# Expert FFN units of the macaron kernel: hidden layer computed in transposed layout, with the chosen expert's first weight staged by the Scalar engine

A Trainium2 kernel in raw Bass, reviewed for correctness before it was run.

## The reference

~~~python
import numpy as np
import jax
import jax.numpy as jnp
def _softmax(x, axis=-1):
    return jax.nn.softmax(x, axis=axis)
def _gelu(x):
    return jax.nn.gelu(x, approximate=True)
def _silu(x):
    return jax.nn.silu(x)
def _sigmoid(x):
    return jax.nn.sigmoid(x)
def _layernorm(x, axis=-1, eps=1e-05):
    m = jnp.mean(x, axis=axis, keepdims=True)
    v = jnp.var(x, axis=axis, keepdims=True)
    return (x - m) / jnp.sqrt(v + eps)
def _scatter_add(tgt, idx, src, axis=0):
    return tgt.at[idx].add(src)
def _segment_sum(src, seg, n):
    return jax.ops.segment_sum(src, seg, n)
kernel_name = 'mk_macaron_d1_jaxref_r8_150ebf'
def setup_inputs(seed: int=0):
    np.random.seed(seed)
    _w = jnp.asarray
    def _L0_attn_setup():
        import jax, jax.numpy as jnp
        import numpy as np
        B, S, E = (2, 512, 128)
        H = 16
        W = 32
        def _chunk3(x):
            prev = jnp.pad(x[:, :-1], ((0, 0), (1, 0), (0, 0), (0, 0), (0, 0)))
            nxt = jnp.pad(x[:, 1:], ((0, 0), (0, 1), (0, 0), (0, 0), (0, 0)))
            return jnp.stack([prev, x, nxt], axis=-1)
        key = jax.random.key(seed)
        ks = jax.random.split(key, 4)
        hs = jax.random.normal(ks[0], (B, S, E), jnp.float32)
        def lin(k):
            kw, kb = jax.random.split(k)
            return (jax.random.normal(kw, (E, E), jnp.float32) * 0.02, jax.random.normal(kb, (E,), jnp.float32) * 0.02)
        Wq, bq = lin(ks[1])
        Wk, bk = lin(ks[2])
        Wv, bv = lin(ks[3])
        return {'hidden_states': hs, 'Wq': Wq, 'bq': bq, 'Wk': Wk, 'bk': bk, 'Wv': Wv, 'bv': bv}
    _L0_attn_in = _L0_attn_setup()
    def _L0_ffn_setup():
        import jax, jax.numpy as jnp
        import numpy as np
        D_MODEL = 128
        N_EXPERTS = 8
        TOP_K = 2
        HIDDEN = 4 * D_MODEL
        key = jax.random.key(seed)
        ks = jax.random.split(key, 6)
        B, S = (2, 256)
        x = jax.random.normal(ks[0], (B, S, D_MODEL), dtype=jnp.float32)
        shared_w1 = jax.random.normal(ks[1], (HIDDEN, D_MODEL), dtype=jnp.float32) * 0.02
        shared_w2 = jax.random.normal(ks[2], (D_MODEL, HIDDEN), dtype=jnp.float32) * 0.02
        experts_w1 = jax.random.normal(ks[3], (N_EXPERTS, HIDDEN, D_MODEL), dtype=jnp.float32) * 0.02
        experts_w2 = jax.random.normal(ks[4], (N_EXPERTS, D_MODEL, HIDDEN), dtype=jnp.float32) * 0.02
        gate_w = jax.random.normal(ks[5], (N_EXPERTS, D_MODEL), dtype=jnp.float32) * 0.02
        return {'x': x, 'shared_w1': shared_w1, 'shared_w2': shared_w2, 'experts_w1': experts_w1, 'experts_w2': experts_w2, 'gate_w': gate_w}
    _L0_ffn_in = _L0_ffn_setup()
    _d = {'L0_attn_hidden_states': _L0_attn_in['hidden_states'], 'L0_attn_Wq': _L0_attn_in['Wq'], 'L0_attn_bq': _L0_attn_in['bq'], 'L0_attn_Wk': _L0_attn_in['Wk'], 'L0_attn_bk': _L0_attn_in['bk'], 'L0_attn_Wv': _L0_attn_in['Wv'], 'L0_attn_bv': _L0_attn_in['bv'], 'L0_ffn_shared_w1': _L0_ffn_in['shared_w1'], 'L0_ffn_shared_w2': _L0_ffn_in['shared_w2'], 'L0_ffn_experts_w1': _L0_ffn_in['experts_w1'], 'L0_ffn_experts_w2': _L0_ffn_in['experts_w2'], 'L0_ffn_gate_w': _L0_ffn_in['gate_w']}
    _x0 = _d['L0_attn_hidden_states']
    _d['L0_attn_hidden_states'] = jax.random.normal(jax.random.fold_in(jax.random.key(seed), 1), (2, 1024, 128), dtype=_x0.dtype)
    del _x0
    return _d
def reference(L0_attn_hidden_states, L0_attn_Wq, L0_attn_bq, L0_attn_Wk, L0_attn_bk, L0_attn_Wv, L0_attn_bv, L0_ffn_shared_w1, L0_ffn_shared_w2, L0_ffn_experts_w1, L0_ffn_experts_w2, L0_ffn_gate_w):
    def _L0_attn_ref(hidden_states, Wq, bq, Wk, bk, Wv, bv):
        import jax, jax.numpy as jnp
        import numpy as np
        B, S, E = (2, 512, 128)
        H = 16
        W = 32
        def _chunk3(x):
            prev = jnp.pad(x[:, :-1], ((0, 0), (1, 0), (0, 0), (0, 0), (0, 0)))
            nxt = jnp.pad(x[:, 1:], ((0, 0), (0, 1), (0, 0), (0, 0), (0, 0)))
            return jnp.stack([prev, x, nxt], axis=-1)
        b, s, e = hidden_states.shape
        h, w = (H, W)
        d = e // h
        nc = s // w
        q = (hidden_states @ Wq.T + bq) * (1.0 / np.sqrt(d))
        k = hidden_states @ Wk.T + bk
        v = hidden_states @ Wv.T + bv
        q = q.reshape(b, s, h, d)
        k = k.reshape(b, s, h, d)
        v = v.reshape(b, s, h, d)
        cq = q.reshape(b, nc, w, h, d)
        ck3 = _chunk3(k.reshape(b, nc, w, h, d))
        scores = jnp.einsum('bcxhd,bcyhde->bcxhey', cq, ck3).reshape(b, s, h, 3 * w)
        ii = jnp.arange(w)[:, None]
        cc = jnp.arange(w + 1)[None, :]
        beg_mask = cc < w - ii
        end_mask = cc >= w - ii
        neg_inf = jnp.array(-jnp.inf, scores.dtype)
        beg = jnp.where(beg_mask[None, :, None, :], neg_inf, scores[:, :w, :, :w + 1])
        scores = scores.at[:, :w, :, :w + 1].set(beg)
        end = jnp.where(end_mask[None, :, None, :], neg_inf, scores[:, s - w:, :, 3 * w - (w + 1):])
        scores = scores.at[:, s - w:, :, 3 * w - (w + 1):].set(end)
        probs = jax.nn.softmax(scores.astype(jnp.float32), axis=-1).astype(hidden_states.dtype)
        cp = probs.reshape(b, nc, w, h, 3, w)
        cv3 = _chunk3(v.reshape(b, nc, w, h, d))
        attn = jnp.einsum('bcwhpd,bcdhep->bcwhe', cp, cv3).reshape(b, s, h, d)
        return attn.reshape(b, s, e)
    def _L0_ffn_ref(x, shared_w1, shared_w2, experts_w1, experts_w2, gate_w):
        import jax, jax.numpy as jnp
        import numpy as np
        D_MODEL = 128
        N_EXPERTS = 8
        TOP_K = 2
        HIDDEN = 4 * D_MODEL
        B, S, D = x.shape
        T = B * S
        x_flat = x.reshape(T, D)
        shared = jnp.einsum('td,dh->th', x_flat, shared_w1.T)
        shared = jnp.einsum('th,hd->td', jax.nn.silu(shared), shared_w2.T)
        gate_logits = x_flat @ gate_w.T
        top_k_gates, top_k_idx = jax.lax.top_k(gate_logits, TOP_K)
        top_k_gates = jax.nn.softmax(top_k_gates, axis=1)
        gates = jnp.zeros((T, N_EXPERTS), dtype=x.dtype)
        gates = gates.at[jnp.arange(T)[:, None], top_k_idx].set(top_k_gates)
        h = jnp.einsum('td,ehd->teh', x_flat, experts_w1)
        expert_out = jnp.einsum('teh,edh->ted', jax.nn.silu(h), experts_w2)
        selected = jnp.einsum('ted,te->td', expert_out, gates)
        return (shared + selected).reshape(B, S, D)
    x = L0_attn_hidden_states
    x = x + 0.5 * _L0_ffn_ref(_layernorm(x, axis=-1), L0_ffn_shared_w1, L0_ffn_shared_w2, L0_ffn_experts_w1, L0_ffn_experts_w2, L0_ffn_gate_w)
    x = x + _L0_attn_ref(_layernorm(x, axis=-1), L0_attn_Wq, L0_attn_bq, L0_attn_Wk, L0_attn_bk, L0_attn_Wv, L0_attn_bv)
    x = x + 0.5 * _L0_ffn_ref(_layernorm(x, axis=-1), L0_ffn_shared_w1, L0_ffn_shared_w2, L0_ffn_experts_w1, L0_ffn_experts_w2, L0_ffn_gate_w)
    return x
_drawn_inputs = setup_inputs
def setup_inputs(seed=0):
    import zlib
    import numpy as np
    out = dict(_drawn_inputs(seed))
    spreads = {}
    factors = {'L0_attn_Wq': 8.0,
     'L0_attn_bq': 26.34,
     'L0_attn_Wk': 8.0,
     'L0_attn_bk': 64.0,
     'L0_attn_bv': 2.703}
    for name, (base, spread) in spreads.items():
        noise = np.random.default_rng([zlib.crc32(name.encode()), seed]).standard_normal(out[name].shape)
        drawn = base * np.exp(spread * noise) if base else spread * noise
        out[name] = jnp.asarray(drawn.astype(out[name].dtype))
    for name, factor in factors.items():
        out[name] = (out[name] * factor).astype(out[name].dtype)
    return out
~~~

## The kernel before

This version passed the check below.

Parts that the change does not touch are left out, as marked.

~~~python
import numpy as np
import concourse.bass as bass
from concourse import mybir
from contextlib import ExitStack
P = 128
B, S, D = 2, 1024, 128
HID, NEXP = 512, 8
SHARED = NEXP
TILES = S // P
KCH = HID // P
SLOT_TILES = (2 * S + NEXP * (P - 1)) // P
ROUTED = B * SLOT_TILES
UNITS = B * TILES + ROUTED
ROUTED0 = [B * TILES, 0]
SHARED0 = [0, ROUTED]
SHARED_BEFORE = [B * TILES, B * TILES]
HEADS, HD, W = 16, 8, 32
CHUNKS = S // W
CPB = P // W
HG = 4
KEYS = 3 * W
VG = W + 1
EPS = 1e-5
MASKED = -1.0e30
_WIDTHS = [("ident", P), ("tri", P), ("ones", P), ("sel", W), ("rep", P), ("beg", KEYS), ("end", KEYS),
           ("qmask", HG), ("gmask", HG), ("dmask", HG), ("rank", NEXP), ("cum", NEXP * NEXP), ("tile_no", SLOT_TILES),
           ("neg_half", TILES)]
CONST = {}
# ... lines 29 to 32 left out
NCONST = _at
def shape_constants():
# ... lines 35 to 51 left out
    put("rank", np.tile(NEXP - np.arange(NEXP), (P, 1)))
    put("cum", np.tile((np.arange(NEXP)[None, :] <= np.arange(NEXP)[:, None]).ravel(), (P, 1)))
    put("tile_no", np.tile(np.arange(SLOT_TILES), (P, 1)))
    put("neg_half", np.full((P, TILES), -0.5))
    return c
def macaron_kernel(nc, x_in, consts, w1t, w2t, gate_wt, wqt, wkt, wvt, bqk, bv_rows, out):
    f32, bf16, i32 = mybir.dt.float32, mybir.dt.bfloat16, mybir.dt.int32
    ALU, ACT, AX = mybir.AluOpType, mybir.ActivationFunctionType, mybir.AxisListType
    ctx = ExitStack()
    with ctx:
        def sb(name, shape, dt=f32):
            return ctx.enter_context(nc.sbuf_tensor(name, shape, dt))
        def sem(name):
            return ctx.enter_context(nc.semaphore(name))
        rows = [nc.dram_tensor(f"expert_rows{b}", (SLOT_TILES * P, D), f32).ap() for b in range(B)]
        yrows = [nc.dram_tensor(f"expert_out{b}", (SLOT_TILES * P, D), f32).ap() for b in range(B)]
        vpad = [nc.dram_tensor(f"v_padded{b}", (S + 2 * W, HG * VG), f32).ap() for b in range(B)]
# ... lines 69 to 95 left out
        rden = sb("rden", [P, TILES])
        gate = sb("gate", [P, B, 2, TILES])
        count = sb("count", [P, NEXP], i32)
        ntile = sb("ntile", [P, NEXP])
# ... lines 100 to 102 left out
        slot = sb("slot", [P, TILES, NEXP])
        slot2 = sb("slot2", [P, 2, TILES, NEXP])
        slotf = sb("slotf", [P, 2, TILES])
        slot_i = sb("slot_i", [P, B, 2, TILES], i32)
        passed = sb("passed", [1, SLOT_TILES, NEXP])
        tile_ef = sb("tile_ef", [1, SLOT_TILES])
        tile_e = sb("tile_e", [1, ROUTED], i32)
        xrow = sb("xrow", [P, 4, D])
        xt = sb("xt", [P, 2, P])
        th = sb("th", [P, 2, HID])
        act = sb("act", [P, 2, HID])
        act_t = sb("act_t", [P, 2, KCH * P])
        yall = sb("yall", [P, ROUTED, D])
        got = sb("got", [P, 2, TILES, D])
        kt = sb("kt", [P, B, HG, S + 2 * W])
        bkg = sb("bkg", [P, HG])
        vsb = sb("vsb", [P, TILES, HG, VG])
        vend = sb("vend", [W, HG, VG])
        vwin = sb("vwin", [KEYS, B, CHUNKS, HG * VG])
        qbd = sb("qbd", [P, 2, P * HG])
        mx = sb("mx", [P, 2, CPB])
# ... lines 124 to 126 left out
        HALF = HG // 2 * CPB
# ... lines 128 to 130 left out
        ps = ctx.enter_context(nc.psum_tensor("ps", [P, 8, 512], f32))
        H_BANK = S_BANK = 0
        TURN_BANK, ROW_BANK, Y_BANK, O_BANK = 2, 3, 4, 4
        Q_BANK = PICK_BANK = 6
        PICK_AT = P
        SIDE_RUN, SIDE_ATTN = (6, 7), (3, 7)
        const_in, w_shared_in, w_in, qkv_in, zeroed = (sem(n) for n in ("const_in", "w_shared_in", "w_in", "qkv_in", "zeroed"))
        x_arrived = [sem(f"x_arrived{b}") for b in range(B)]
        zero_set, preset, bf_ready = sem("zero_set"), sem("preset"), sem("bf_ready")
        dve_step = sem("dve_step")
        vare_ready, rstd_ready, xn_ready = sem("vare_ready"), sem("rstd_ready"), sem("xn_ready")
        half_turned, half_copied = sem("half_turned"), sem("half_copied")
        logits_ready, chosen_ready, pos_ready = sem("logits_ready"), sem("chosen_ready"), sem("pos_ready")
        gap_ready, egap_ready, route_ready = sem("gap_ready"), sem("egap_ready"), sem("route_ready")
        scattered = [sem(f"scattered{b}") for b in range(B)]
        row_in = [sem(f"row_in{i}") for i in range(4)]
        xt_turned, xt_ready, h_ready, th_ready, act_ready = (sem(n) for n in ("xt_turned", "xt_ready", "h_ready", "th_ready", "act_ready"))
        act_turned, act_t_ready, y_ready, y_copied = (sem(n) for n in ("act_turned", "act_t_ready", "y_ready", "y_copied"))
        y_stored = [sem(f"y_stored{b}") for b in range(B)]
        gathered = [sem(f"gathered{t}") for t in range(TILES)]
        k_proj, k_ready, v_proj, v_ready, v_stored, vwin_in = (sem(n) for n in ("k_proj", "k_ready", "v_proj", "v_ready", "v_stored", "vwin_in"))
        q_proj, q_ready, s_ready, mx_ready, cen_ready, prob_ready = (sem(n) for n in ("q_proj", "q_ready", "s_ready", "mx_ready", "cen_ready", "prob_ready"))
        prob_turned, prob_t_ready, o_ready, omix_ready, sel_ready, x2_ready = (sem(n) for n in ("prob_turned", "prob_t_ready", "o_ready", "omix_ready", "sel_ready", "x2_ready"))
        rsum_ready, rmask_ready, bkg_ready = sem("rsum_ready"), sem("rmask_ready"), sem("bkg_ready")
        combined, stored = sem("combined"), sem("stored")
        GROUPS = [(lo, min(lo + 4, SLOT_TILES)) for lo in range(0, SLOT_TILES, 4)]
        V_PAD = 2 * B
        AU = TILES * HG
        R0B0, R0B1, A_B0, A_B1, R1B0, R1B1 = range(6)
        def routed(r, i):
            return ROUTED0[r] <= i < ROUTED0[r] + ROUTED
        def unit_no(r, i):
            return r * UNITS + i
        def routed_no(r, i):
            return r * ROUTED + (i - ROUTED0[r])
        block = ctx.enter_context(nc.Block())
        @block.sync
        def _(sp):
            sp.dma_start(x[:, 0:TILES], x_in[0].rearrange("(t p) d -> p t d", p=P)).then_inc(x_arrived[0], 16)
            sp.dma_start(w1[:, SHARED], w1t[:, SHARED]).then_inc(w_shared_in, 16)
            sp.dma_start(w2[:, SHARED], w2t[:, SHARED]).then_inc(w_shared_in, 16)
            sp.dma_start(x[:, TILES:], x_in[1].rearrange("(t p) d -> p t d", p=P)).then_inc(x_arrived[1], 16)
            sp.dma_start(w1[:, 0:NEXP], w1t[:, 0:NEXP]).then_inc(w_in, 16)
            sp.dma_start(w2[:, 0:NEXP], w2t[:, 0:NEXP]).then_inc(w_in, 16)
            for dst, src in ((wq, wqt), (wk, wkt), (wv, wvt), (bias, bqk), (bv, bv_rows)):
                sp.dma_start(dst[:, :], src).then_inc(qkv_in, 16)
# ... lines 177 to 180 left out
            def load_rows(r, b, lo, n):
                for j in range(n):
# ... lines 183 to 185 left out
                    k = no % 4 if isinstance(lo, int) else (r * ROUTED + b * SLOT_TILES + j) % 4
                    sp.dma_start(xrow[:, k], rows[b][bass.ds((lo + j) * P, P), :]).then_inc(row_in[k], 16)
            def store_y(r, b, lo, n):
                sp.wait_ge(y_copied, lo + (unit_no(r, ROUTED0[r]) + b * SLOT_TILES + n))
                sp.dma_start(yrows[b][bass.ds(lo * P, n * P), :].rearrange("(t p) d -> p t d", p=P),
                             yall[:, bass.ds(lo + b * SLOT_TILES, n), :]).then_inc(y_stored[b], 16)
            def last_stores(r, b, groups):
                for lo, hi in groups:
# ... lines 194 to 224 left out
            for b in range(B):
                for h in range(2):
                    lo, n = h * TILES // 2, TILES // 2
                    sp.wait_ge(y_copied, unit_no(1, SHARED0[1]) + b * TILES + lo + n)
                    sp.dma_start(out[b, lo * P:(lo + n) * P].rearrange("(t p) d -> p t d", p=P),
                                 x[:, b * TILES + lo:b * TILES + lo + n]).then_inc(stored, 16)
            sp.wait_ge(stored, 16 * 2 * B)
        @block.gpsimd
        def _(pool):
# ... lines 234 to 242 left out
            def scatter(f, b):
                pool.wait_ge(route_ready, f * B + b + 1)
                if f == 0:
                    pool.wait_ge(zeroed, 16 * B)
                for t in range(TILES):
                    for k in range(2):
                        pool.indirect_dma_start(
                            out=rows[b], out_offset=bass.IndirectOffsetOnAxis(ap=slot_i[:, b, k, t:t + 1], axis=0),
                            in_=xn[:, b * TILES + t, :], in_offset=None).then_inc(scattered[b], 16)
            def gather(f, b):
                if f * B + b:
                    pool.wait_ge(combined, (f * B + b) * TILES)
                pool.wait_ge(y_stored[b], 16 * len(GROUPS) * (f + 1))
                for t in range(TILES):
                    for k in range(2):
                        pool.indirect_dma_start(
                            out=got[:, k, t, :], out_offset=None, in_=yrows[b],
                            in_offset=bass.IndirectOffsetOnAxis(ap=slot_i[:, b, k, t:t + 1], axis=0)).then_inc(gathered[t], 16)
            norm(R0B0)
            pool.memset(vsb[:, :, :, W:VG], 1.0).then_inc(preset, 1)
# ... lines 263 to 278 left out
        def _(s):
# ... lines 280 to 283 left out
            for b in range(B):
                s.dma_start(rows[b].rearrange("(t p) d -> p t d", p=P),
                            zero[:, :].unsqueeze(1).to_broadcast([P, SLOT_TILES, D])).then_inc(zeroed, 16)
            def copy_halves(n, b, banks):
                for h in range(2):
                    s.wait_ge(half_turned, 2 * n + h + 1)
                    lo = b * TILES + 4 * h
                    s.activation(xnt[:, lo:lo + 4, :].rearrange("p t n -> p (t n)"), ps[:, banks[h], :], ACT.Copy).then_inc(half_copied, 1)
            def exp_gap(r):
                s.wait_ge(gap_ready, r + 1)
                s.activation(egap[:, :], gap[:, :], ACT.Exp).then_inc(egap_ready, 1)
            def keys(b, banks):
                if b == 0:
                    s.wait_ge(preset, 6)
                    s.wait_ge(bkg_ready, 1)
                for h in range(2):
                    s.wait_ge(k_proj, 2 * b + h + 1)
                    for g in range(HG):
                        last = s.activation(kt[:, b, g, W + h * 512:W + (h + 1) * 512], ps[:, banks[h], :], ACT.Identity,
                                            bias=bkg[:, g:g + 1], scale=const("gmask")[:, g:g + 1])
                    last.then_inc(k_ready, 1)
            def copy_act(no, k):
                s.wait_ge(act_turned, no + 1)
                if not isinstance(no, int) or no >= 2:
                    s.wait_ge(y_ready, no - 1)
                s.activation(act_t[:, k, :], ps[:, TURN_BANK, :], ACT.Copy, scale=0.5).then_inc(act_t_ready, 1)
            def tanh(no, k):
                s.wait_ge(h_ready, no + 1)
                if not isinstance(no, int) or no >= 2:
                    s.wait_ge(act_ready, no - 1)
                s.activation(th[:, k, :], ps[:, H_BANK + k, :], ACT.Tanh, scale=0.5).then_inc(th_ready, 1)
            def units(r, lo, hi):
                def unit(i, k):
                    if not (isinstance(i, int) and i < 2):
                        copy_act(i + (unit_no(r, 0) - 2), k)
                    tanh(i + unit_no(r, 0), k)
                while r == 0 and lo < min(4, hi):
                    unit(lo, lo % 2)
                    lo += 1
                if hi - lo >= 6:
                    even = lo + (hi - lo) // 2 * 2
                    with s.Fori(lo, even - 1, 2) as i:
                        for j in range(2):
                            unit(i + j, (lo + j) % 2)
                    lo = even
                for i in range(lo, hi):
                    unit(i, i % 2)
            def drain(r):
                for i in range(UNITS - 2, UNITS):
                    copy_act(unit_no(r, i), i % 2)
            def exp(no, k):
                s.wait_ge(cen_ready, no + 1)
                if not isinstance(no, int) or no >= 2:
                    s.wait_ge(prob_turned, no - 1)
                s.activation(prob[:, k], cen[:, k], ACT.Exp).then_inc(prob_ready, 1)
            def copy_prob(no, k):
                s.wait_ge(prob_turned, no + 1)
                if not isinstance(no, int) or no >= 2:
                    s.wait_ge(o_ready, no - 1)
                s.activation(prob_t[:, k, :], ps[0:KEYS, TURN_BANK, :], ACT.Copy).then_inc(prob_t_ready, 1)
            def attn(b, lo, hi):
                v0 = b * AU
                def unit(v, k):
# ... lines 347 to 352 left out
                if hi - lo >= 6 and lo >= 1:
                    even = lo + (hi - lo) // 2 * 2
                    with s.Fori(lo, even - 1, 2) as v:
                        for j in range(2):
                            unit(v + j, (lo + j) % 2)
                    lo = even
                for v in range(lo, hi):
                    unit(v, v % 2)
            copy_halves(R0B0, 0, SIDE_RUN)
            units(0, 0, 2)
            exp_gap(0)
            units(0, 2, 8)
            copy_halves(R0B1, 1, SIDE_RUN)
            units(0, 8, 10)
            exp_gap(1)
            units(0, 10, 58)
            copy_halves(A_B0, 0, SIDE_RUN)
            units(0, 58, 59)
            keys(0, SIDE_RUN)
            units(0, 59, UNITS)
            drain(0)
            attn(0, 0, 26)
            copy_halves(A_B1, 1, SIDE_ATTN)
            attn(0, 26, 27)
            keys(1, SIDE_ATTN)
            attn(0, 27, AU)
            copy_prob(AU - 1, 1)
            attn(1, 0, 5)
            copy_halves(R1B0, 0, SIDE_ATTN)
            attn(1, 5, 9)
            exp_gap(2)
            attn(1, 9, AU)
            copy_prob(2 * AU - 1, 1)
            units(1, 0, 4)
            copy_halves(R1B1, 1, SIDE_RUN)
            units(1, 4, 6)
            exp_gap(3)
            units(1, 6, UNITS)
            drain(1)
        @block.tensor
        def _(pe):
            def turn_halves(n, b, banks):
                pe.wait_ge(xn_ready, n + 1)
                for h in range(2):
                    for t in range(4):
                        last = pe.transpose(ps[:, banks[h], t * P:(t + 1) * P], xn[:, b * TILES + 4 * h + t, :], ident)
                    last.then_inc(half_turned, 1)
            def logits(n, b, banks):
                pe.wait_ge(half_copied, 2 * n + 2)
                for t in range(TILES):
                    last = pe.matmul(ps[:, banks[0], t * NEXP:(t + 1) * NEXP], xnt[:, b * TILES + t, :], gw[:, :],
                                     start=True, stop=True)
                last.then_inc(logits_ready, 1)
            def ranks(r, banks):
                pe.wait_ge(chosen_ready, r + 1)
# ... lines 408 to 411 left out
                pe.matmul(ps[:, banks[1], 0:(TILES + 1) * NEXP], tri_bf[:, :], chosen[:, :, :].rearrange("p t e -> p (t e)"),
                          start=False, stop=True, skip_group_check=True).then_inc(pos_ready, 1)
            def key_proj(n, b, banks):
                pe.wait_ge(half_copied, 2 * n + 2)
                if b == 0:
                    pe.wait_ge(qkv_in, 16 * 5)
                for h in range(2):
                    lo = b * TILES + 4 * h
                    pe.matmul(ps[:, banks[h], :], wk[:, :], xnt[:, lo:lo + 4, :].rearrange("p t n -> p (t n)"),
                              start=True, stop=True).then_inc(k_proj, 1)
            def value_proj(b, banks):
                for h in range(2):
                    pe.wait_ge(k_ready, 2 * b + h + 1)
                    for t in range(4):
                        last = pe.matmul(ps[:, banks[h], t * P:(t + 1) * P], xnt[:, b * TILES + 4 * h + t, :], wv[:, :],
                                         start=True, stop=True)
                    last.then_inc(v_proj, 1)
            expert = {}
            def turn_rows(r, i):
                no = routed_no(r, i)
                pe.wait_ge(row_in[no % 4], 16 * (no // 4 + 1))
                if no >= 1:
                    pe.wait_ge(xt_ready, no)
                pe.transpose(ps[:, ROW_BANK, 0:P], xrow[:, no % 4, :], ident).then_inc(xt_turned, 1)
                x_at = i - ROUTED0[r]
                expert[i] = pe.value_load(tile_e[0:1, x_at:x_at + 1], min_val=0, max_val=NEXP - 1)
            def up(r, i):
                no = unit_no(r, i)
                if no >= 2:
                    pe.wait_ge(act_ready, no - 1)
                if routed(r, i):
                    pe.wait_ge(xt_ready, routed_no(r, i) + 1)
                    pe.matmul(ps[:, H_BANK + i % 2, :], xt[:, routed_no(r, i) % 2, :],
                              w1[:, bass.ds(expert[i], 1), :].rearrange("p a n -> p (a n)"), start=True, stop=True)\
                      .then_inc(h_ready, 1)
                else:
                    pe.matmul(ps[:, H_BANK + i % 2, :], xnt[:, i - SHARED0[r], :], w1[:, SHARED, :], start=True, stop=True)\
                      .then_inc(h_ready, 1)
            def down(r, i):
                no = unit_no(r, i)
                pe.wait_ge(act_t_ready, no + 1)
                if no >= 2:
                    pe.wait_ge(y_copied, no - 1)
                for c in range(KCH):
                    w = w2[:, bass.ds(expert[i], 1), c, :].rearrange("p a n -> p (a n)") if routed(r, i) else w2[:, SHARED, c, :]
                    last = pe.matmul(ps[:, Y_BANK + i % 2, 0:D], act_t[:, i % 2, c * P:(c + 1) * P], w,
                                     start=(c == 0), stop=(c == KCH - 1))
                last.then_inc(y_ready, 1)
                expert.pop(i, None)
            def turn_act(r, i):
                no = unit_no(r, i)
                pe.wait_ge(act_ready, no + 1)
                if no >= 1:
                    pe.wait_ge(act_t_ready, no)
                for c in range(KCH):
                    last = pe.transpose(ps[:, TURN_BANK, c * P:(c + 1) * P], act[:, i % 2, c * P:(c + 1) * P], ident)
                last.then_inc(act_turned, 1)
            def units(r, lo, hi):
                for i in range(lo, hi):
                    if i < UNITS:
                        up(r, i)
                    if i + 1 < UNITS and routed(r, i + 1):
                        turn_rows(r, i + 1)
                    if i >= 2:
                        down(r, i - 2)
                    if 1 <= i <= UNITS:
                        turn_act(r, i - 1)
            def q_block(b, blk):
                no = b * TILES + blk
                if no:
                    pe.wait_ge(q_ready, no)
                if max(no - 2, b * TILES) > 0:
                    pe.wait_ge(x2_ready, max(no - 2, b * TILES))
                pe.matmul(ps[:, Q_BANK, 0:P], wq[:, :], xnt[:, b * TILES + blk, :], start=True, stop=True).then_inc(q_proj, 1)
            def scores(b, v):
                blk, g, no = v // HG, v % HG, b * AU + v
# ... lines 488 to 491 left out
                for c in range(CPB):
# ... lines 493 to 497 left out
                    if mask:
                        last = pe.matmul(dst, rep, const(mask), start=False, stop=True)
                last.then_inc(s_ready, 1)
            def turn_prob(b, v):
                no = b * AU + v
# ... lines 503 to 505 left out
                for c in range(CPB):
                    last = pe.transpose(ps[0:KEYS, TURN_BANK, c * P:(c + 1) * P], prob[:, v % 2, c, :], ident)
                last.then_inc(prob_turned, 1)
            def mix(b, v):
                blk, g, no = v // HG, v % HG, b * AU + v
# ... lines 511 to 514 left out
                for c in range(CPB):
                    at = ((g % 2) * CPB + c) * VG
                    last = pe.matmul(ps[:, O_BANK + half % 2, at:at + VG], prob_t[:, v % 2, c * P:(c + 1) * P],
                                     vwin[:, b, blk * CPB + c, g * VG:(g + 1) * VG], start=True, stop=True)
                last.then_inc(o_ready, 1)
            def pick(b, blk):
                no = b * TILES + blk
                pe.wait_ge(omix_ready, 2 * no + 2)
                pe.wait_ge(q_ready, min(no + 3, (b + 1) * TILES))
                if no >= 1:
                    pe.wait_ge(x2_ready, no)
                for c in range(CPB):
                    last = pe.matmul(ps[c * W:(c + 1) * W, PICK_BANK, PICK_AT:PICK_AT + D], sel,
                                     omix[:, :, :, :].rearrange("p z (g c) n -> p (z g) c n", c=CPB)[:, :, c, :],
                                     start=True, stop=True)
                last.then_inc(sel_ready, 1)
            def attn(b, lo, hi):
                for v in range(lo, hi):
                    if v < AU:
# ... lines 534 to 550 left out
            turn_halves(R0B1, 1, SIDE_RUN)
            units(0, 7, 8)
            logits(R0B1, 1, SIDE_RUN)
            units(0, 8, 11)
            ranks(1, SIDE_RUN)
            units(0, 11, ROUTED0[0] - 1)
            pe.wait_ge(route_ready, B)
            pe.wait_ge(w_in, 16 * 2)
            units(0, ROUTED0[0] - 1, 57)
            turn_halves(A_B0, 0, SIDE_RUN)
            units(0, 57, 58)
            key_proj(A_B0, 0, SIDE_RUN)
            units(0, 58, 60)
            value_proj(0, SIDE_RUN)
            units(0, 60, UNITS + 2)
            pe.wait_ge(act_t_ready, UNITS)
            pe.wait_ge(y_copied, UNITS)
            pe.wait_ge(v_ready, 2)
            q_block(0, 0)
            attn(0, 0, 2)
            pe.wait_ge(vwin_in, 16 * 3)
            attn(0, 2, 26)
            turn_halves(A_B1, 1, SIDE_ATTN)
            attn(0, 26, 27)
            key_proj(A_B1, 1, SIDE_ATTN)
# ... lines 576 to 589 left out
            pick(1, TILES - 1)
            pe.wait_ge(route_ready, 3)
            pe.wait_ge(x2_ready, B * TILES)
            turn_rows(1, 0)
            units(1, 0, 4)
            turn_halves(R1B1, 1, SIDE_RUN)
            logits(R1B1, 1, SIDE_RUN)
            units(1, 4, 7)
            ranks(3, SIDE_RUN)
            units(1, 7, SLOT_TILES - 1)
            pe.wait_ge(route_ready, 4)
            units(1, SLOT_TILES - 1, UNITS + 2)
        @block.vector
        def _(v):
            steps = [0]
            def step(ins):
                steps[0] += 1
                ins.then_inc(dve_step, 1)
                v.wait_ge(dve_step, steps[0])
            def norm_stats(b):
                for t in range(TILES):
                    last = v.bn_stats(stats[:, t, :], x[:, b * TILES + t, :])
                step(last)
            def norm_var(b):
                for t in range(TILES):
                    last = v.bn_aggr(mv[:, t, :], stats[:, t, :])
                step(last)
                v.tensor_scalar(vare[:, :], mv[:, :, 1], EPS, None, ALU.add).then_inc(vare_ready, 1)
            def norm_apply(n, b):
                v.wait_ge(rstd_ready, n + 1)
                for t in range(TILES):
                    last = v.tensor_scalar(xn[:, b * TILES + t, :], x[:, b * TILES + t, :], mv[:, t, 0:1], rstd[:, t:t + 1],
                                           ALU.subtract, ALU.mult)
                last.then_inc(xn_ready, 1)
            def over_experts(a):
                return a.unsqueeze(2).to_broadcast([P, TILES, NEXP])
            rank = const("rank").unsqueeze(1).to_broadcast([P, TILES, NEXP])
            def choose(k):
# ... lines 628 to 630 left out
                step(v.tensor_reduce(best[:, :], hit[:, :, :], AX.X, ALU.max))
                step(v.tensor_tensor(onehot[:, k], rank, over_experts(best[:, :]), ALU.is_equal))
            def first_choice(r, banks):
                v.wait_ge(logits_ready, r + 1)
                step(v.tensor_copy(logit[:, :, :], ps[:, banks[0], 0:TILES * NEXP].rearrange("p (t e) -> p t e", e=NEXP)))
                choose(0)
            def second_choice():
                step(v.scalar_tensor_tensor(logit[:, :, :], onehot[:, 0], -3.0e38, logit[:, :, :], ALU.mult, ALU.add))
                choose(1)
                v.tensor_tensor(chosen[:, 0:TILES, :], onehot[:, 0], onehot[:, 1], ALU.add).then_inc(chosen_ready, 1)
                v.tensor_tensor(gap[:, :], top[:, 1, :], top[:, 0, :], ALU.subtract).then_inc(gap_ready, 1)
            def gates(r, b):
                v.wait_ge(egap_ready, r + 1)
                step(v.tensor_scalar(rden[:, :], egap[:, :], 1.0, None, ALU.add))
                step(v.reciprocal(rden[:, :], rden[:, :]))
                step(v.tensor_scalar(gate[:, b, 0, :], rden[:, :], 0.5, None, ALU.mult))
                step(v.tensor_tensor(gate[:, b, 1, :], gate[:, b, 0, :], egap[:, :], ALU.mult))
            def expert_tiles(r, b, banks):
                v.wait_ge(pos_ready, r + 1)
                step(v.tensor_scalar(count[:, :], ps[:, banks[1], TILES * NEXP:(TILES + 1) * NEXP], float(P - 1), None, ALU.add))
                step(v.tensor_scalar(count[:, :], count[:, :], P.bit_length() - 1, None, ALU.logical_shift_right))
                step(v.tensor_copy(ntile[:, :], count[:, :]))
                step(v.tensor_tensor(ends8[:, :, :], ntile[:, :].unsqueeze(1).to_broadcast([P, NEXP, NEXP]),
                                     const("cum").rearrange("p (a c) -> p a c", c=NEXP), ALU.mult))
                step(v.tensor_reduce(end_tile[:, :], ends8[:, :, :], AX.X, ALU.add))
                step(v.tensor_tensor(passed[:, :, :], end_tile[0:1, :].unsqueeze(1).to_broadcast([1, SLOT_TILES, NEXP]),
                                     const("tile_no")[0:1, :].unsqueeze(2).to_broadcast([1, SLOT_TILES, NEXP]), ALU.is_le))
                step(v.tensor_reduce(tile_ef[:, :], passed[:, :, :], AX.X, ALU.add))
                step(v.tensor_scalar(tile_e[:, b * SLOT_TILES:(b + 1) * SLOT_TILES], tile_ef[:, :], float(NEXP - 1), None, ALU.min))
            def expert_rows(b, banks):
                pos = ps[:, banks[1], 0:TILES * NEXP].rearrange("p (t e) -> p t e", e=NEXP)
# ... lines 662 to 666 left out
                step(v.tensor_reduce(slotf[:, :, :], slot2[:, :, :, :], AX.X, ALU.add))
                v.tensor_copy(slot_i[:, b, :, :], slotf[:, :, :]).then_inc(route_ready, 1)
            def combine(f, b, t):
                v.wait_ge(gathered[t], 16 * 2 * (f * B + b + 1))
                xs = x[:, b * TILES + t, :]
                step(v.scalar_tensor_tensor(xs, got[:, 0, t, :], gate[:, b, 0, t:t + 1], xs, ALU.mult, ALU.add))
                v.scalar_tensor_tensor(xs, got[:, 1, t, :], gate[:, b, 1, t:t + 1], xs, ALU.mult, ALU.add).then_inc(combined, 1)
                v.wait_ge(combined, (f * B + b) * TILES + t + 1)
            def copy_xt(r, no, k):
                v.wait_ge(xt_turned, no + 1)
                if not isinstance(no, int) or no >= 2:
                    v.wait_ge(h_ready, no - 1 + SHARED_BEFORE[r])
                v.tensor_copy(xt[:, k, :], ps[:, ROW_BANK, 0:P]).then_inc(xt_ready, 1)
            def silu(no, k):
                v.wait_ge(th_ready, no + 1)
                if not isinstance(no, int) or no >= 2:
                    v.wait_ge(act_turned, no - 1)
                v.scalar_tensor_tensor(act[:, k, :], th[:, k, :], 1.0, ps[:, H_BANK + k, :], ALU.add, ALU.mult).then_inc(act_ready, 1)
            def take_y(r, i, k, is_routed):
                v.wait_ge(y_ready, i + (unit_no(r, 0) + 1))
                y = ps[:, Y_BANK + k, 0:D]
                if is_routed:
                    at = i - ROUTED0[r]
                    v.tensor_copy(yall[:, bass.ds(at, 1), :].rearrange("p a n -> p (a n)"), y).then_inc(y_copied, 1)
                else:
                    xs = x[:, i - SHARED0[r], :]
                    if r == 1:
                        v.wait_ge(combined, (2 * B - 1) * TILES + max(0, i - SHARED0[1] - TILES + 1))
                    v.scalar_tensor_tensor(xs, y, 0.5, xs, ALU.mult, ALU.add).then_inc(y_copied, 1)
            def unit(r, i):
                if i + 1 < UNITS and routed(r, i + 1):
                    copy_xt(r, routed_no(r, i + 1), (i + 1) % 2)
                silu(unit_no(r, i), i % 2)
                if i >= 2:
                    take_y(r, i - 2, i % 2, routed(r, i - 2))
            def routed_units(r, lo, hi):
                assert (hi - lo) % 2 == 0 and routed(r, lo - 2) and routed(r, hi)
                with v.Fori(lo, hi - 1, 2) as i:
                    for j in range(2):
                        k = (lo + j) % 2
                        copy_xt(r, i + (routed_no(r, 0) + j + 1), 1 - k)
                        silu(i + (unit_no(r, 0) + j), k)
                        take_y(r, i + (j - 2), k, True)
            def drain(r):
                for i in range(UNITS - 2, UNITS):
                    take_y(r, i, i % 2, routed(r, i))
            qmask = const("qmask").unsqueeze(1).to_broadcast([P, P, HG])
            def values(b, banks):
                for h in range(2):
                    v.wait_ge(v_proj, 2 * b + h + 1)
                    for g in range(HG):
                        last = v.tensor_tensor(vsb[:, 4 * h:4 * h + 4, g, 0:W],
                                               ps[:, banks[h], :].rearrange("p (t g n) -> p t g n", g=HG, n=W)[:, :, g, :],
                                               bv[:, g * W:(g + 1) * W].unsqueeze(1).to_broadcast([P, 4, W]), ALU.add)
                    last.then_inc(v_ready, 1)
            def spread_q(no, ring):
                v.wait_ge(q_proj, no + 1)
                if not isinstance(no, int) or no >= 2:
                    v.wait_ge(s_ready, (no - 1) * HG)
                v.scalar_tensor_tensor(qbd[:, ring, :].rearrange("p (q h) -> p q h", h=HG),
                                       ps[:, Q_BANK, 0:P].unsqueeze(2).to_broadcast([P, P, HG]), bias[:, 0:1],
                                       qmask, ALU.add, ALU.mult).then_inc(q_ready, 1)
            def centre(no, k):
                sc = ps[:, S_BANK + k, 0:CPB * KEYS].rearrange("p (c n) -> p c n", n=KEYS)
# ... lines 731 to 737 left out
            def residual(no):
                v.wait_ge(sel_ready, no + 1)
                xb = x[:, bass.ds(no, 1), :].rearrange("p a n -> p (a n)")
                v.tensor_tensor(xb, ps[:, PICK_BANK, PICK_AT:PICK_AT + D], xb, ALU.add).then_inc(x2_ready, 1)
            def attn_unit(b, blk, g, ring):
                no = blk + b * TILES
# ... lines 744 to 753 left out
            def weigh_half(no, z):
# ... lines 755 to 758 left out
                v.tensor_tensor(rmask[:, z], rsum[:, z, :].unsqueeze(2).to_broadcast([P, HALF, HG]),
                                const("dmask").unsqueeze(1).to_broadcast([P, HALF, HG]), ALU.mult).then_inc(rmask_ready, 1)
                if not isinstance(no, int) or no >= 1:
                    v.wait_ge(sel_ready, no)
                v.wait_ge(rmask_ready, no * 2 + (z + 1))
                v.tensor_tensor(omix[:, z].rearrange("p a (h d) -> p a h d", d=HD),
                                o[:, :, 0:W].rearrange("p a (h d) -> p a h d", d=HD),
                                rmask[:, z].unsqueeze(3).to_broadcast([P, HALF, HG, HD]), ALU.mult).then_inc(omix_ready, 1)
            def attn_blocks(b, lo, hi):
                with v.Fori(lo, hi - 1, 2) as blk:
                    for j in range(2):
# ... lines 770 to 815 left out
            routed_units(0, 18, 46)
            v.wait_ge(y_copied, B * TILES)
            for t in range(TILES):
                unit(0, 46 + t)
# ... lines 820 to 827 left out
            v.wait_ge(qkv_in, 16 * 5)
            v.tensor_scalar(bkg[:, :], const("gmask"), bias[:, 1:2], None, ALU.mult).then_inc(bkg_ready, 1)
            unit(0, 58)
            unit(0, 59)
# ... lines 832 to 910 left out
def kernel(**inputs):
# ... lines 912 to 930 left out
    args = [nc.dram_tensor(k, v.shape, mybir.dt.from_np(v.dtype), kind="ExternalInput").ap() for k, v in arrays.items()]
    out = nc.dram_tensor("out", (B, S, D), mybir.dt.float32, kind="ExternalOutput").ap()
# ... lines 933 to 936 left out
~~~

## The change

The up projection now uses the weight as the stationary operand and the transposed token rows as the moving operand, so the hidden activations come out with hidden units on partitions. They can then feed the down projection directly, which removes the four PE transposes and the PSUM-to-SBUF copy per unit. For routed units the Scalar engine reads the expert number and copies that expert's `w1` into a two-slot buffer, `w1u`, one unit ahead. The pipeline becomes one unit shorter, and the 0.5 of the SiLU moves into the gates and the shared-expert factor.

~~~diff
--- before.py
+++ after.py
@@ -108,11 +108,11 @@
         tile_ef = sb("tile_ef", [1, SLOT_TILES])
         tile_e = sb("tile_e", [1, ROUTED], i32)
         xrow = sb("xrow", [P, 4, D])
         xt = sb("xt", [P, 2, P])
-        th = sb("th", [P, 2, HID])
-        act = sb("act", [P, 2, HID])
-        act_t = sb("act_t", [P, 2, KCH * P])
+        th = sb("th", [P, 2, KCH * P])
+        act = sb("act", [P, 2, KCH * P])
+        w1u = sb("w1u", [P, 2, HID])
         yall = sb("yall", [P, ROUTED, D])
         got = sb("got", [P, 2, TILES, D])
         kt = sb("kt", [P, B, HG, S + 2 * W])
         bkg = sb("bkg", [P, HG])
@@ -144,9 +144,9 @@
         gap_ready, egap_ready, route_ready = sem("gap_ready"), sem("egap_ready"), sem("route_ready")
         scattered = [sem(f"scattered{b}") for b in range(B)]
         row_in = [sem(f"row_in{i}") for i in range(4)]
         xt_turned, xt_ready, h_ready, th_ready, act_ready = (sem(n) for n in ("xt_turned", "xt_ready", "h_ready", "th_ready", "act_ready"))
-        act_turned, act_t_ready, y_ready, y_copied = (sem(n) for n in ("act_turned", "act_t_ready", "y_ready", "y_copied"))
+        w1u_ready, y_ready, y_copied = (sem(n) for n in ("w1u_ready", "y_ready", "y_copied"))
         y_stored = [sem(f"y_stored{b}") for b in range(B)]
         gathered = [sem(f"gathered{t}") for t in range(TILES)]
         k_proj, k_ready, v_proj, v_ready, v_stored, vwin_in = (sem(n) for n in ("k_proj", "k_ready", "v_proj", "v_ready", "v_stored", "vwin_in"))
         q_proj, q_ready, s_ready, mx_ready, cen_ready, prob_ready = (sem(n) for n in ("q_proj", "q_ready", "s_ready", "mx_ready", "cen_ready", "prob_ready"))
@@ -301,37 +301,31 @@
                     for g in range(HG):
                         last = s.activation(kt[:, b, g, W + h * 512:W + (h + 1) * 512], ps[:, banks[h], :], ACT.Identity,
                                             bias=bkg[:, g:g + 1], scale=const("gmask")[:, g:g + 1])
                     last.then_inc(k_ready, 1)
-            def copy_act(no, k):
-                s.wait_ge(act_turned, no + 1)
-                if not isinstance(no, int) or no >= 2:
-                    s.wait_ge(y_ready, no - 1)
-                s.activation(act_t[:, k, :], ps[:, TURN_BANK, :], ACT.Copy, scale=0.5).then_inc(act_t_ready, 1)
+            def place_w1(r, i, k):
+                e = s.value_load(tile_e[0:1, bass.ds(i - ROUTED0[r], 1)], min_val=0, max_val=NEXP - 1)
+                no = i + routed_no(r, 0)
+                if not isinstance(i, int) or no >= 2:
+                    s.wait_ge(h_ready, no - 1 + SHARED_BEFORE[r])
+                s.activation(w1u[:, k, :], w1[:, bass.ds(e, 1), :].rearrange("p a n -> p (a n)"), ACT.Copy).then_inc(w1u_ready, 1)
             def tanh(no, k):
                 s.wait_ge(h_ready, no + 1)
                 if not isinstance(no, int) or no >= 2:
                     s.wait_ge(act_ready, no - 1)
                 s.activation(th[:, k, :], ps[:, H_BANK + k, :], ACT.Tanh, scale=0.5).then_inc(th_ready, 1)
             def units(r, lo, hi):
-                def unit(i, k):
-                    if not (isinstance(i, int) and i < 2):
-                        copy_act(i + (unit_no(r, 0) - 2), k)
-                    tanh(i + unit_no(r, 0), k)
-                while r == 0 and lo < min(4, hi):
-                    unit(lo, lo % 2)
-                    lo += 1
-                if hi - lo >= 6:
-                    even = lo + (hi - lo) // 2 * 2
-                    with s.Fori(lo, even - 1, 2) as i:
-                        for j in range(2):
-                            unit(i + j, (lo + j) % 2)
-                    lo = even
                 for i in range(lo, hi):
-                    unit(i, i % 2)
-            def drain(r):
-                for i in range(UNITS - 2, UNITS):
-                    copy_act(unit_no(r, i), i % 2)
+                    unit(r, i, i % 2)
+            def unit(r, i, k):
+                if not isinstance(i, int) or routed(r, i + 1) and i + 1 < UNITS:
+                    place_w1(r, i + 1, 1 - k)
+                tanh(i + unit_no(r, 0), k)
+            def routed_units(r, lo, hi):
+                assert routed(r, lo + 1) and routed(r, hi) and (hi - lo) % 2 == 0
+                with s.Fori(lo, hi - 1, 2) as i:
+                    for j in range(2):
+                        unit(r, i + j, (lo + j) % 2)
             def exp(no, k):
                 s.wait_ge(cen_ready, no + 1)
                 if not isinstance(no, int) or no >= 2:
                     s.wait_ge(prob_turned, no - 1)
@@ -364,14 +358,18 @@
             units(0, 2, 8)
             copy_halves(R0B1, 1, SIDE_RUN)
             units(0, 8, 10)
             exp_gap(1)
-            units(0, 10, 58)
+            units(0, 10, 15)
+            s.wait_ge(route_ready, B)
+            s.wait_ge(w_in, 16 * 2)
+            units(0, 15, 18)
+            routed_units(0, 18, 56)
+            units(0, 56, 58)
             copy_halves(A_B0, 0, SIDE_RUN)
             units(0, 58, 59)
             keys(0, SIDE_RUN)
             units(0, 59, UNITS)
-            drain(0)
             attn(0, 0, 26)
             copy_halves(A_B1, 1, SIDE_ATTN)
             attn(0, 26, 27)
             keys(1, SIDE_ATTN)
@@ -382,14 +380,19 @@
             attn(1, 5, 9)
             exp_gap(2)
             attn(1, 9, AU)
             copy_prob(2 * AU - 1, 1)
+            s.wait_ge(route_ready, 3)
+            place_w1(1, 0, 0)
             units(1, 0, 4)
             copy_halves(R1B1, 1, SIDE_RUN)
             units(1, 4, 6)
             exp_gap(3)
-            units(1, 6, UNITS)
-            drain(1)
+            units(1, 6, 8)
+            routed_units(1, 8, 22)
+            s.wait_ge(route_ready, 4)
+            routed_units(1, 22, 44)
+            units(1, 44, UNITS)
         @block.tensor
         def _(pe):
             def turn_halves(n, b, banks):
                 pe.wait_ge(xn_ready, n + 1)
@@ -440,43 +443,35 @@
                 if no >= 2:
                     pe.wait_ge(act_ready, no - 1)
                 if routed(r, i):
                     pe.wait_ge(xt_ready, routed_no(r, i) + 1)
-                    pe.matmul(ps[:, H_BANK + i % 2, :], xt[:, routed_no(r, i) % 2, :],
-                              w1[:, bass.ds(expert[i], 1), :].rearrange("p a n -> p (a n)"), start=True, stop=True)\
-                      .then_inc(h_ready, 1)
+                    pe.wait_ge(w1u_ready, routed_no(r, i) + 1)
+                    w, rows_t = w1u[:, routed_no(r, i) % 2, :], xt[:, routed_no(r, i) % 2, :]
                 else:
-                    pe.matmul(ps[:, H_BANK + i % 2, :], xnt[:, i - SHARED0[r], :], w1[:, SHARED, :], start=True, stop=True)\
-                      .then_inc(h_ready, 1)
+                    w, rows_t = w1[:, SHARED, :], xnt[:, i - SHARED0[r], :]
+                for c in range(KCH):
+                    last = pe.matmul(ps[:, H_BANK + i % 2, c * P:(c + 1) * P], w[:, c * P:(c + 1) * P], rows_t,
+                                     start=True, stop=True)
+                last.then_inc(h_ready, 1)
             def down(r, i):
                 no = unit_no(r, i)
-                pe.wait_ge(act_t_ready, no + 1)
+                pe.wait_ge(act_ready, no + 1)
                 if no >= 2:
                     pe.wait_ge(y_copied, no - 1)
                 for c in range(KCH):
                     w = w2[:, bass.ds(expert[i], 1), c, :].rearrange("p a n -> p (a n)") if routed(r, i) else w2[:, SHARED, c, :]
-                    last = pe.matmul(ps[:, Y_BANK + i % 2, 0:D], act_t[:, i % 2, c * P:(c + 1) * P], w,
+                    last = pe.matmul(ps[:, Y_BANK + i % 2, 0:D], act[:, i % 2, c * P:(c + 1) * P], w,
                                      start=(c == 0), stop=(c == KCH - 1))
                 last.then_inc(y_ready, 1)
                 expert.pop(i, None)
-            def turn_act(r, i):
-                no = unit_no(r, i)
-                pe.wait_ge(act_ready, no + 1)
-                if no >= 1:
-                    pe.wait_ge(act_t_ready, no)
-                for c in range(KCH):
-                    last = pe.transpose(ps[:, TURN_BANK, c * P:(c + 1) * P], act[:, i % 2, c * P:(c + 1) * P], ident)
-                last.then_inc(act_turned, 1)
             def units(r, lo, hi):
                 for i in range(lo, hi):
                     if i < UNITS:
                         up(r, i)
                     if i + 1 < UNITS and routed(r, i + 1):
                         turn_rows(r, i + 1)
-                    if i >= 2:
-                        down(r, i - 2)
-                    if 1 <= i <= UNITS:
-                        turn_act(r, i - 1)
+                    if i >= 1:
+                        down(r, i - 1)
             def q_block(b, blk):
                 no = b * TILES + blk
                 if no:
                     pe.wait_ge(q_ready, no)
@@ -561,10 +556,10 @@
             units(0, 57, 58)
             key_proj(A_B0, 0, SIDE_RUN)
             units(0, 58, 60)
             value_proj(0, SIDE_RUN)
-            units(0, 60, UNITS + 2)
-            pe.wait_ge(act_t_ready, UNITS)
+            units(0, 60, UNITS + 1)
+            pe.wait_ge(act_ready, UNITS)
             pe.wait_ge(y_copied, UNITS)
             pe.wait_ge(v_ready, 2)
             q_block(0, 0)
             attn(0, 0, 2)
@@ -597,9 +592,9 @@
             units(1, 4, 7)
             ranks(3, SIDE_RUN)
             units(1, 7, SLOT_TILES - 1)
             pe.wait_ge(route_ready, 4)
-            units(1, SLOT_TILES - 1, UNITS + 2)
+            units(1, SLOT_TILES - 1, UNITS + 1)
         @block.vector
         def _(v):
             steps = [0]
             def step(ins):
@@ -642,9 +637,9 @@
             def gates(r, b):
                 v.wait_ge(egap_ready, r + 1)
                 step(v.tensor_scalar(rden[:, :], egap[:, :], 1.0, None, ALU.add))
                 step(v.reciprocal(rden[:, :], rden[:, :]))
-                step(v.tensor_scalar(gate[:, b, 0, :], rden[:, :], 0.5, None, ALU.mult))
+                step(v.tensor_scalar(gate[:, b, 0, :], rden[:, :], 0.25, None, ALU.mult))
                 step(v.tensor_tensor(gate[:, b, 1, :], gate[:, b, 0, :], egap[:, :], ALU.mult))
             def expert_tiles(r, b, banks):
                 v.wait_ge(pos_ready, r + 1)
                 step(v.tensor_scalar(count[:, :], ps[:, banks[1], TILES * NEXP:(TILES + 1) * NEXP], float(P - 1), None, ALU.add))
@@ -679,9 +674,9 @@
                 v.tensor_copy(xt[:, k, :], ps[:, ROW_BANK, 0:P]).then_inc(xt_ready, 1)
             def silu(no, k):
                 v.wait_ge(th_ready, no + 1)
                 if not isinstance(no, int) or no >= 2:
-                    v.wait_ge(act_turned, no - 1)
+                    v.wait_ge(y_ready, no - 1)
                 v.scalar_tensor_tensor(act[:, k, :], th[:, k, :], 1.0, ps[:, H_BANK + k, :], ALU.add, ALU.mult).then_inc(act_ready, 1)
             def take_y(r, i, k, is_routed):
                 v.wait_ge(y_ready, i + (unit_no(r, 0) + 1))
                 y = ps[:, Y_BANK + k, 0:D]
@@ -691,25 +686,25 @@
                 else:
                     xs = x[:, i - SHARED0[r], :]
                     if r == 1:
                         v.wait_ge(combined, (2 * B - 1) * TILES + max(0, i - SHARED0[1] - TILES + 1))
-                    v.scalar_tensor_tensor(xs, y, 0.5, xs, ALU.mult, ALU.add).then_inc(y_copied, 1)
+                    v.scalar_tensor_tensor(xs, y, 0.25, xs, ALU.mult, ALU.add).then_inc(y_copied, 1)
             def unit(r, i):
                 if i + 1 < UNITS and routed(r, i + 1):
                     copy_xt(r, routed_no(r, i + 1), (i + 1) % 2)
                 silu(unit_no(r, i), i % 2)
-                if i >= 2:
-                    take_y(r, i - 2, i % 2, routed(r, i - 2))
+                if i >= 1:
+                    take_y(r, i - 1, (i - 1) % 2, routed(r, i - 1))
             def routed_units(r, lo, hi):
-                assert (hi - lo) % 2 == 0 and routed(r, lo - 2) and routed(r, hi)
+                assert (hi - lo) % 2 == 0 and routed(r, lo - 1) and routed(r, hi)
                 with v.Fori(lo, hi - 1, 2) as i:
                     for j in range(2):
                         k = (lo + j) % 2
                         copy_xt(r, i + (routed_no(r, 0) + j + 1), 1 - k)
                         silu(i + (unit_no(r, 0) + j), k)
-                        take_y(r, i + (j - 2), k, True)
+                        take_y(r, i + (j - 1), 1 - k, True)
             def drain(r):
-                for i in range(UNITS - 2, UNITS):
+                for i in range(UNITS - 1, UNITS):
                     take_y(r, i, i % 2, routed(r, i))
             qmask = const("qmask").unsqueeze(1).to_broadcast([P, P, HG])
             def values(b, banks):
                 for h in range(2):
~~~

## The check

The check is the build for the chip, then a run in the instruction-level simulator with its race detector on. The run must end, and the outputs must be finite and agree with the reference within bounds. The ways it can end:

A. it passes
B. a data race: two accesses to the same memory (SBUF, PSUM or DRAM) that nothing orders, a PSUM bank conflict among them
C. a semaphore race: a wait that different increments can meet, or an increment or clear that is not ordered with a wait and can change what the wait sees
D. deadlock or hang: instructions wait on each other for ever, whether the build finds the cycle, the simulator stops, or the run times out
E. NaN or inf turns up in an output or on the way
F. wrong values: finite, but they differ from the reference by more than the check allows
G. a read of memory that was never written or still holds another tile's data, or an access out of bounds
H. the build refuses the kernel: no space, an operand or instruction that the hardware rules do not allow, or a check of the builder such as low-precision accumulation
I. the chip stops the program with an error

## The review, before the run

Constants: `SLOT_TILES` = 23, `ROUTED` = 46, `UNITS` = 62. `unit_no` = `routed_no` + 16 in both rounds.

**w1u (ACT writes, PE reads).**
- `place_w1` runs for i+1 inside ACT unit i. In round 0 that covers 16..61 from units 15..60. In round 1 it is the explicit `place_w1(1, 0, 0)` plus units 0..44. Each round makes 46 increments, which matches `pe.wait_ge(w1u_ready, routed_no(r, i) + 1)`.
- Slot `1 - k` equals `routed_no % 2`, because both routed offsets (-16 and 46) are even.
- Reuse waits for `h_ready >= no - 1 + 16`, which is the last up matmul of routed no-2. At the round change, no=46 waits for 61, so unit 60, the last user of slot 0, is done.

**tile_e and w1 read by ACT.**
- Round 0 waits for `route_ready` 2 and `w_in` 32 before unit 15.
- In round 1, `routed_units(1, 8, 22)` reads at most index 22, the last of batch 0. The wait for 4 comes before index 23 is read.
- The vector's rewrite of indices 23..45 overlaps ACT reads only at other addresses.

**act, th and the H banks.**
- `silu` waits for `y_ready >= no - 1`, which is down of unit no-2, the last reader of that `act` slot.
- `down` waits for `act_ready >= no + 1`.
- `tanh` and `up` both wait for `act_ready >= no - 1`, which frees the `th` slot and the H bank.
- Four `start=True` matmuls write disjoint columns of one bank and nothing accumulates across them. The Trainium skill's "PSUM — Partial Sum Buffer" says that start clears bits and not data. `value_proj` already uses this form.

**Y banks and the shorter lag.**
- PE iteration i is now up(i), turn_rows(i+1), down(i-1). Vector unit i takes y(i-1) from bank `(i-1)%2`, written as `1 - k` in the loop.
- The PE ends at `UNITS + 1` and the vector drain takes only unit 61, so there are 62 `y_copied` per round.
- Vector unit i still needs PE iterations up to i. PE iteration i still needs `silu(i-1)`. The alignment of the side work is unchanged.

**Deadlock.**
- up(i) now needs ACT unit i-1 to have started.
- `copy_halves(A_B0)` sits before ACT unit 58 and needs PE work issued before iteration 57. That iteration needs place(57), which is in unit 56.
- `keys(0)` follows ACT unit 58 and needs `key_proj` from before iteration 58. place(59) is already issued by then.
- `exp_gap(3)` precedes ACT unit 6. PE iteration 6 needs only place(6), from unit 5.
- The `route_ready` 4 wait on ACT stands at the same unit as the PE's.

**Lost ordering.** The PE no longer learns ACT progress through `act_t_ready`. Each ACT side read of PSUM has its own wait (`half_copied`, `k_ready`). `TURN_BANK` now serves only the probabilities. `pe.wait_ge(act_ready, UNITS)` still frees banks 0 and 1 for the scores.

**Layout and numerics.** Stationary `w[:, c*P:(c+1)*P]` is [d, hidden] and moving `rows_t` is [d, token], so the result is [hidden, token]. That is the stationary layout `down` wants against `w2[:, e, c, :]`. `act` holds 2·SiLU. The gate factor and the shared factor both go from 0.5 to 0.25, and the second gate derives from the first. The folding is exact.

**Space.** `w1u` takes the size `act_t` had, and there is one semaphore fewer.

**Least trust.**
- `s.value_load(tile_e[0:1, bass.ds(i - ROUTED0[r], 1)])` inside a `Fori` loads from a register-held address. The visible kernel only does static value loads, so the builder could object.
- The placement of `combine(1, 1, t)` on the vector is not shown. Shared `take_y(54 + t)` waits for it and now runs in unit 55+t instead of 56+t. A combine placed between those two units would hang. Combines issued after units 54+t would be in time.

Chances: A 75%, B 4%, C 1%, D 7%, E 1%, F 2%, G 1%, H 8%, I 1%.

Forecast: A.

## The result

The version passed the check.

## An earlier try

An earlier version of this change failed with a data race:

~~~text
RaceCondition: Single-core race (core 0)
READ(w1) without proper synchronization with prior op WRITE(w1) that updates w_in to 16, but this READ only waited on w_in >= 0. The prior op is SDMA packets on HWDGE queue of SP (qSPDynamicHW) engines 0,1,2,3,4,5,6,7,8,9,10,11,12,13,14,15 (#4 on engine 0).
Prior Instruction I-56 :  SP DMACopy out=[dt.float32@w1_set:[[4608, 128], [1, 4096]]] in=[dt.float32@w1t_set:[[4608, 128], [1, 4096]]] queue=qSPDynamicHW mode=Copy oob_is_err=True cce_op=AluOpType.bypass single_packet=False ant_dge_precooked=True  update:S[w_in]+=16
Current Instruction I-980 : ACT Activation out=[dt.float32@w1u_set:[[1024, 128], [1, 512]]] in=[dt.float32@w1_set:R[Activation_tmp_978][[4608, 128], [1, 512]], 0, 1, 0] func=ActivationFunctionType.Copy  update:S[w1u_ready]++1
~~~

From that version to this one:

~~~diff
--- before.py
+++ after.py
@@ -353,22 +353,22 @@
                 for v in range(lo, hi):
                     unit(v, v % 2)
             copy_halves(R0B0, 0, SIDE_RUN)
             units(0, 0, 2)
             exp_gap(0)
             units(0, 2, 8)
             copy_halves(R0B1, 1, SIDE_RUN)
             units(0, 8, 10)
             exp_gap(1)
-            units(0, 10, 16)
+            units(0, 10, 15)
             s.wait_ge(route_ready, B)
             s.wait_ge(w_in, 16 * 2)
-            units(0, 16, 18)
+            units(0, 15, 18)
             routed_units(0, 18, 56)
             units(0, 56, 58)
             copy_halves(A_B0, 0, SIDE_RUN)
             units(0, 58, 59)
             keys(0, SIDE_RUN)
             units(0, 59, UNITS)
             attn(0, 0, 26)
             copy_halves(A_B1, 1, SIDE_ATTN)
             attn(0, 26, 27)
~~~

## Why

**The first expert weight read against its load.** The Scalar engine works one unit ahead: ACT unit i calls `place_w1(r, i + 1, 1 - k)`. In round 0 routed units start at 16 (`ROUTED0 = [B * TILES, 0]`), so unit 15 already reads an expert slice of `w1`. This version breaks the static run after `units(0, 10, 15)` and then issues `s.wait_ge(route_ready, B)` and `s.wait_ge(w_in, 16 * 2)`.

The earlier try decides this place. It had `units(0, 10, 16)` in front of the same two waits. Only one `place_w1` call came before them, the one for unit 16 made in unit 15, so the flagged copy into `w1u` is that one. The tool says the read "only waited on w_in >= 0".

Nothing else in the lines shown covers that read. It is routed number 0, so `no >= 2` is false and `place_w1` skips its `h_ready` wait, which would have asked only for 15. The PE has its own `pe.wait_ge(w_in, 16 * 2)`, but it follows `units(0, 11, ROUTED0[0] - 1)`, that is iterations up to 14. ACT's last wait on the PE was `h_ready` 15, from up(14), which precedes it.

**Why the earlier wait causes no hang.** The PE waits for the same `route_ready` before iteration 15, so `tanh` of unit 15 could not have run sooner anyway. In round 1 ACT waits for `route_ready` 4 after `routed_units(1, 8, 22)`. Its last unit, 21, places 22, the last tile of batch 0. The PE waits at the same point, before iteration `SLOT_TILES - 1` = 22. A loop bound of 24 there would have read indices 23 and 24 before that wait (not run).

**Reuse of `w1u`.** Routed unit no occupies slot `no % 2`. From `no` = 2 on, its copy waits for `h_ready` of `no - 1 + SHARED_BEFORE[r]` = no + 15. That is the count reached by the up projection of routed unit no - 2, whose unit number is no + 14. The `tanh` that precedes the copy on ACT already waits for at least that count, so this wait repeats an ordering that is there. Each round places 46 times, which meets `pe.wait_ge(w1u_ready, routed_no(r, i) + 1)`.

**`act` and the shorter lag.** `silu` now waits for `y_ready` at `no - 1`, reached by the down projection of unit no - 2, the last reader of that `act` slot. The PE runs `down(r, i - 1)` in iteration i, and the vector takes unit i - 1 from bank `(i - 1) % 2`, written `1 - k` in the loop. The PE ends at `UNITS + 1` and `drain` takes one unit, so all 62 are counted.

**Values.** `w[:, c * P:(c + 1) * P]` as stationary operand and `rows_t` as moving operand give hidden units on partitions and tokens along the free axis. `down` needs its stationary operand in that layout. `act` holds twice the SiLU. The first gate factor and the shared factor both go to 0.25, and the second gate is built from the first, so one change reaches both. Leaving one of them at 0.5 would double that branch (not run).

**What the evidence leaves open.** The earlier report names only `w1`. The vector work that covered the early read of `tile_e` there is left out above. The placement of `combine` on the vector is also left out. The pass shows it is in time, but not by what margin.

## On a chip

The pass says nothing of speed, nor how close the outputs come to the bounds on a chip. The skill page on ScalarE's activation LUTs describes Tanh as a piecewise cubic fit with an error budget, so the margin for silicon is open; no chip run is shown.

## The review in hindsight

The review was right. The deciding step was: "Round 0 waits for `route_ready` 2 and `w_in` 32 before unit 15." That is exactly the line the earlier try had one unit later. The review had already counted that unit 15 places unit 16, so both halves of the argument were there. It did not say that the `w_in` wait must precede the copy made in unit 15, nor that `place_w1` has no other wait for routed number 0.

The two places it trusted least turned out sound: the builder and the simulator accepted `value_load` at a register-held address inside `Fori`, and the moved `take_y` did not hang. The second could not be closed from the lines printed.

One step counts from the iteration after the turning work. It says `copy_halves(A_B0)` needs PE work before iteration 57 and that "That iteration needs place(57)". Both statements hold, but the turning work comes right after iteration 56, and the PE's own `w1u_ready` waits before it go only up to `place(56)`, from ACT unit 55. The conclusion stands.

## What to carry to other kernels

When a change gives an engine a prefetch one unit ahead, its first access moves one unit earlier, and the waits for its sources must move with it; count which unit makes the first call. A wait that another engine already holds on the same load does not protect the new reader unless that reader waits on something that comes after it. Look hardest at the first trips, where guards such as `no >= 2` drop the reuse wait and any ordering it would have brought.
